# A change to a kernel

A Trainium2 kernel in raw Bass for eight cores. Each change is traced through the code before it is run; then its result is given, and at the end why.

## The inputs

From the reference program:

~~~python
kernel_name = 'mk_seq_preln_d1_jaxref_1024_f5beac'
def setup_inputs(seed: int = 0):
    np.random.seed(seed)
    _w = jnp.asarray
    def _L0_attn_setup():
        import jax, jax.numpy as jnp
        import numpy as np
        HEADS = 16
        key = jax.random.key(seed)
        k0, k1, k2, k3 = jax.random.split(key, 4)
        B, S, E, D = (4, 2048, 1024, 64)
        return {'x': jax.random.normal(k0, (B, S, E), dtype=jnp.float32), 'Wq': jax.random.normal(k1, (E, D), dtype=jnp.float32) * E ** (-0.5), 'Wk': jax.random.normal(k2, (E, D), dtype=jnp.float32) * E ** (-0.5), 'Wv': jax.random.normal(k3, (E, D), dtype=jnp.float32) * E ** (-0.5)}
    _L0_attn_in = _L0_attn_setup()
    def _L0_ffn_setup():
        import jax, jax.numpy as jnp
        import numpy as np
        DIM = 1024
        def _reference_tuple_inner(x, W_r, W_k, W_v, mu_r, mu_k):
            B, T, C = x.shape
            x_prev = jnp.concatenate([jnp.zeros((B, 1, C), x.dtype), x[:, :-1, :]], axis=1)
            xr = mu_r * x + (1.0 - mu_r) * x_prev
            xk = mu_k * x + (1.0 - mu_k) * x_prev
            r = jax.nn.sigmoid(jnp.einsum('btc,dc->btd', xr, W_r))
            k = jnp.einsum('btc,dc->btd', xk, W_k)
            k_act = jnp.square(jax.nn.relu(k))
            out = r * jnp.einsum('btc,dc->btd', k_act, W_v)
            new_state = x[:, -1, :]
            return (out, new_state)
        key = jax.random.key(seed)
        ks = jax.random.split(key, 6)
        B, T, C = (8, 2048, DIM)
        x = jax.random.normal(ks[0], (B, T, C), dtype=jnp.float32)
        s = 1.0 / np.sqrt(C)
        W_r = jax.random.uniform(ks[1], (C, C), jnp.float32, -s, s)
        W_k = jax.random.uniform(ks[2], (C, C), jnp.float32, -s, s)
        W_v = jax.random.uniform(ks[3], (C, C), jnp.float32, -s, s)
        mu_r = jax.random.uniform(ks[4], (C,), jnp.float32)
        mu_k = jax.random.uniform(ks[5], (C,), jnp.float32)
        return {'x': x, 'W_r': W_r, 'W_k': W_k, 'W_v': W_v, 'mu_r': mu_r, 'mu_k': mu_k}
    _L0_ffn_in = _L0_ffn_setup()
    _d = {
        "L0_attn_x": _L0_attn_in["x"],
        "L0_attn_Wq": _L0_attn_in["Wq"],
        "L0_attn_Wk": _L0_attn_in["Wk"],
        "L0_attn_Wv": _L0_attn_in["Wv"],
        "L0_ffn_W_r": _L0_ffn_in["W_r"],
        "L0_ffn_W_k": _L0_ffn_in["W_k"],
        "L0_ffn_W_v": _L0_ffn_in["W_v"],
        "L0_ffn_mu_r": _L0_ffn_in["mu_r"],
        "L0_ffn_mu_k": _L0_ffn_in["mu_k"],
    }
    _x0 = _d["L0_attn_x"]
    _d["L0_attn_x"] = jax.random.normal(jax.random.fold_in(jax.random.key(seed), 1), (4, 4096, 1024), dtype=_x0.dtype)
    del _x0
    return _d
~~~

## The kernel

This version passes the check below. Parts that the changes do not touch are left out, as marked.

~~~python
import numpy as np
from contextlib import ExitStack
import concourse.bass as bass
import concourse.mybir as mybir
from concourse.bass_utils import run_bass_kernel_spmd
F32 = mybir.dt.float32
BF16 = mybir.dt.bfloat16
AF = mybir.ActivationFunctionType
ALU = mybir.AluOpType
AX = mybir.AxisListType
S = 4096
C = 1024
D = 64
CT = 8
KT = 32
TT = 32
TOWN = 16
# ... lines 18 to 26 left out
FBLK = [1, 2, 3, 0]
LN2SEQ = [3] + list(range(4, 16)) + [0, 1, 2]
# ... lines 29 to 36 left out
def unit_counts(groups):
    units = [u for g in groups for u in g]
    ends = [sum(len(g) for g in groups[:n + 1]) for n in range(len(groups))]
    after = {}
    begun = 0
    ready = ends[0]
    credit = T_EXP[1024]
    for i in range(4, TT):
        for h in range(4):
            credit += T_PIECE
            if t_after(i, h) is not None:
                credit += T_TR
            if h == 2 and i % 4 == 1 and i > 5:
                credit += T_MX
            if h == 1 and i % 4 == 1 and i > 5:
                ready = ends[(i - 5) // 4]
            n = 0
            while begun < ready and credit >= 0:
                credit += T_FILL[units[begun][2]] - T_EXP[units[begun][2]]
                begun += 1
# ... lines 57 to 63 stand in the diff
        for n in range(4):
            groups[n].append((kt, 512 * n, 512))
    for kt in range(4, 8):
        groups[1].append((kt, 0, 1024))
    for kt in range(8, 12):
        groups[2].append((kt, 0, 1024))
    for kt in range(4, 12):
        groups[3].append((kt, 1024, 1024))
    for kt in range(12, 16):
        for i0 in (0, 1024):
            groups[3].append((kt, i0, 1024))
    for kt in range(16, 20):
        for i0 in (0, 1024):
            groups[4].append((kt, i0, 1024))
    for kt in range(16):
        groups[5].append((kt, 2048, 1024))
# ... lines 80 to 88 left out
def build_program():
    nc = bass.Bass("TRN2", target_bir_lowering=False)
    x_in = nc.dram_tensor("x_in", [2048, C], F32, kind="ExternalInput").ap()
    xt_in = nc.dram_tensor("xt_in", [TT, 128, C], F32, kind="ExternalInput").ap()
    wqkv_in = nc.dram_tensor("wqkv_in", [128, CT * 192], F32, kind="ExternalInput").ap()
# ... lines 94 to 111 left out
    for n, g in enumerate(groups):
        for u in g:
# ... lines 114 to 116 left out
            k_ = pieces.get(u[0], 0)
            ell_col.append(8 * u[0] + k_)
            pieces[u[0]] = k_ + 1
# ... lines 120 to 133 left out
    bank = 0
    for u in range(NU):
        if u >= NF2:
            f_of.append((u - NF2 + 2) % 3)
            f_off.append(0)
            continue
# ... lines 140 to 162 left out
    with ctx:
# ... lines 164 to 183 left out
        rstd2 = e(nc.sbuf_tensor("rstd2", [128, TOWN], F32))
        nmr2 = e(nc.sbuf_tensor("nmr2", [128, TOWN], F32))
# ... lines 186 to 198 left out
        wc_cm = [nc.sbuf_tensor("wqkvc", [128, CT, 194], BF16)]
        wqkvc, = opens(wc_cm)
        closes(wc_cm)
        vs = e(nc.sbuf_tensor("vs", [128, KT * D], BF16))
        xf_cm = [nc.sbuf_tensor("xf", [128, TOWN, D], F32)]
# ... lines 204 to 207 left out
        w_cm = [nc.sbuf_tensor("wqkvf", [128, CT, 192], F32),
                nc.sbuf_tensor("wqkvb", [128, CT, 192], BF16),
                nc.sbuf_tensor("x0f", [128, 4, C], F32)]
        wqkvf, wqkvb, x0f = opens(w_cm)
        closes(w_cm)
        x1_cm = [nc.sbuf_tensor("x1", [128, TOWN, C], F32)]
        x1, = [e(cm) for cm in x1_cm]
        r1a_cm = [nc.sbuf_tensor("xT", [128, TT, CT, 128], BF16)]
        xT, = opens(r1a_cm)
        closes(r1a_cm)
        r1b_cm = [nc.sbuf_tensor("wr", [128, 8, C], BF16),
                  nc.sbuf_tensor("wk", [128, 8, C], BF16),
                  nc.sbuf_tensor("wv2", [128, 8, C], BF16),
                  nc.sbuf_tensor("z1T", [128, 8, 1040], BF16)]
        wr, wk, wv2, z1T = [e(cm) for cm in r1b_cm]
        fold_cm = [nc.sbuf_tensor("fold", [128, 896], F32),
                   nc.sbuf_tensor("qq", [128, 4, 2, 128], BF16),
                   nc.sbuf_tensor("vt", [128, KT, D], BF16)]
        fold, qq, vt = opens(fold_cm)
        closes(fold_cm)
        r1c_cm = [nc.sbuf_tensor("xr", [128, 8, 512], BF16),
                  nc.sbuf_tensor("z1", [128, 2, C], BF16),
# ... lines 230 to 235 stand in the diff
        qk, Prot, junk = opens(r2a_cm)
        closes(r2a_cm)
        qk1, qk2 = qk[:, 0, :], qk[:, 1, :]
        r2b_cm = [nc.sbuf_tensor("dxk", [128, 2, 8, 512], BF16),
                  nc.sbuf_tensor("rr", [128, 4, C], BF16),
                  nc.sbuf_tensor("ka", [128, 8, 512], BF16),
                  nc.sbuf_tensor("tmp", [128, C], F32),
                  nc.sbuf_tensor("out_tok", [128, TOWN, D], F32),
                  nc.sbuf_tensor("rl", [128, 2, 1024], BF16)]
        dxk, rr, ka, tmp, out_tok, rl = [e(cm) for cm in r2b_cm]
        w8 = tmp[:, 0:512].rearrange("p (a d) -> p a d", d=D)
        od8 = tmp[:, 512:1024].rearrange("p (a d) -> p a d", d=D)
        F = [e(nc.psum_tensor(f"F{i}", [128, 1024], F32)) for i in range(2)]
        tx_cm = [nc.psum_tensor(f"tx{i}", [128, 8, 128], BF16) for i in range(2)]
        tx = opens(tx_cm)
        closes(tx_cm)
# ... lines 252 to 257 left out
        F.append(e(nc.psum_tensor("F2", [128, 1024], F32)))
        tb_cm = [nc.psum_tensor(f"tb{i}", [128, 8, 128], BF16) for i in range(2)]
        tb = opens(tb_cm)
        closes(tb_cm)
        tf_cm = [nc.psum_tensor(f"tf{i}", [128, 512], F32) for i in range(2)]
        tf = opens(tf_cm)
        closes(tf_cm)
        mxp = pj[3]
        mxt = mt[3][:, :, 0:256]
        acc = e(nc.psum_tensor("acc", [128, TOWN, D], F32))
        sem = lambda name: e(nc.semaphore(name))
        D_ID = sem("D_ID")
        D_W = sem("D_W")
        D_C = sem("D_C")
        D_XT = [sem(f"D_XT{s}") for s in range(len(NX))]
        D_R = [sem(f"D_R{t}") for t in range(TOWN)]
# ... lines 274 to 280 stand in the diff
        P_CS = sem("P_CS")
        V_W = sem("V_W")
        P_PR = sem("P_PR")
        V_ST = sem("V_ST")
        G_ST = sem("G_ST")
        V_E = sem("V_E")
        V_V = sem("V_V")
        P_T = sem("P_T")
        V_T = sem("V_T")
        P_MX = sem("P_MX")
        V_MX = sem("V_MX")
        P_S = sem("P_S")
        A_EXP = sem("A_EXP")
        V_VS = sem("V_VS")
        P_O = sem("P_O")
# ... lines 296 to 301 stand in the diff
        A_SD = sem("A_SD")
        A_Z1 = sem("A_Z1")
        P_T2 = sem("P_T2")
        V_T2 = sem("V_T2")
        A_T2 = sem("A_T2")
        G_C0 = sem("G_C0")
        V_D = sem("V_D")
        V_XR = sem("V_XR")
        V_XK = sem("V_XK")
        P_R = sem("P_R")
        A_SIG = sem("A_SIG")
        P_K = sem("P_K")
        A_RL = sem("A_RL")
        A_KA = sem("A_KA")
        P_F = sem("P_F")
        V_TMP = sem("V_TMP")
        V_Y = sem("V_Y")
        P_H = sem("P_H")
        V_H = sem("V_H")
        G_H = sem("G_H")
        block = e(nc.Block())
        def own_p(kt):
            return P0[:, kt, :] if kt < 16 else Prot[:, kt % 4, :]
        xt_of = [n for n, w in enumerate(NX) for _ in range(w)]
        xt_at = [sum(NX[:n]) for n in range(len(NX))]
# ... lines 327 to 340 stand in the diff
        for q in range(4):
# ... lines 342 to 348 stand in the diff
                         in_=wqkv_in).then_inc(D_W, 16)
            for i in range(2):
                sy.dma_start(out=x0f[:, i, :], in_=xt_in[i]).then_inc(D_XT[i], 16)
            sy.dma_start(out=identf[:, :], in_=id_in).then_inc(D_ID, 16)
            for i in range(2, 4):
                sy.dma_start(out=x0f[:, i, :], in_=xt_in[i]).then_inc(D_XT[i], 16)
            sy.dma_start(out=mu[:, :], in_=mu_in).then_inc(D_C, 16)
            sy.dma_start(out=hmask[:, :], in_=hmask_in).then_inc(D_C, 16)
            sy.dma_start(out=xh[:, :], in_=xh_in).then_inc(D_C, 16)
            for t_ in range(TOWN):
# ... lines 359 to 385 stand in the diff
                        sy.wait_ge(V_Y, 4 * q + j + 1 + h)
                        sy.dma_start(out=y_out[t_ * 128:(t_ + 1) * 128, cs],
                                     in_=x1[:, t_, cs]).then_inc(D_Y, 16)
            sy.wait_ge(D_Y, 16 * (TOWN + 2))
        @block.gpsimd
        def _(g):
            g.wait_ge(D_W, 16)
            for n, w in enumerate(NX):
                if n < 4:
                    continue
                i = xt_at[n]
                g.dma_start(out=xT[:, i:i + w, :, :].rearrange("p n a b -> p n (a b)"),
                            in_=xt_in[i:i + w].rearrange("n p c -> p n c")).then_inc(D_XT[n], 16)
            g.wait_ge(V_C, 1)
            for i in range(TT):
                g.wait_ge(V_ST, 3 * i + 3)
# ... lines 402 to 406 left out
            for t_ in range(TOWN):
                g.wait_ge(D_R[t_], 16)
                n = 4 * t_
                g.tensor_tensor(fold[:, 0:512], x1[:, t_, 0:512], x1[:, t_, 512:1024],
                                ALU.add).then_inc(G_XF, 1)
                g.wait_ge(G_XF, n + 1)
                g.tensor_tensor(fold[:, 512:768], fold[:, 0:256], fold[:, 256:512],
                                ALU.add).then_inc(G_XF, 1)
                g.wait_ge(G_XF, n + 2)
                g.tensor_tensor(fold[:, 768:896], fold[:, 512:640], fold[:, 640:768],
                                ALU.add).then_inc(G_XF, 1)
                g.wait_ge(G_XF, n + 3)
                g.tensor_tensor(xf[:, t_, :], fold[:, 768:832], fold[:, 832:896],
                                ALU.add).then_inc(G_XF, 1)
                if t_ == 4:
                    g.dma_start(out=wk[:, :, :].rearrange("p a b -> p (a b)"),
                                in_=wk_in).then_inc(D_WK, 16)
                if t_ == 8:
                    g.dma_start(out=wv2[:, :, :].rearrange("p a b -> p (a b)"),
                                in_=wv2_in).then_inc(D_WV2, 16)
            for i in (1, 2):
                a, b = LN2GRP[i]
                g.wait_ge(V_ST2, 7 * i + 6)
                g.wait_ge(R_ST2, i)
# ... lines 431 to 437 stand in the diff
            g.tensor_tensor(hs[:, 4:5], hs[:, 3:4], mhalf[:, 0:1], ALU.pow).then_inc(G_H, 1)
        @block.vector
        def _(v):
            v.memset(mhalf[:, :], -0.5).then_inc(V_C, 1)
            v.memset(onesb[:, :], 1.0).then_inc(V_C, 1)
            v.memset(dumb[:, :], 0.0).then_inc(V_C, 1)
            v.memset(onesf[:, :], 1.0).then_inc(V_C, 1)
            v.memset(wqkvc[:, :, 192:194], 1.0).then_inc(V_W, 1)
            v.wait_ge(D_W, 16)
            for h in range(2):
                v.tensor_copy(wqkvb[:, 4 * h:4 * h + 4, :],
                              wqkvf[:, 4 * h:4 * h + 4, :]).then_inc(V_W, 1)
            v.wait_ge(P_CS, 1)
            v.tensor_scalar(wmean[:, :], mxp[:, 0:192], RC, None, ALU.mult).then_inc(V_W, 1)
            v.wait_ge(V_W, 4)
            for h in range(2):
                v.tensor_tensor(wqkvc[:, 4 * h:4 * h + 4, 0:192], wqkvf[:, 4 * h:4 * h + 4, :],
                                bass.AP(wmean, 0, [[192, 128], [0, 4], [1, 192]]),
# ... lines 456 to 458 left out
            v.tensor_scalar(identc[:, :], identf[:, :], RC, None, ALU.mult).then_inc(V_C, 1)
            def stats(i):
# ... lines 461 to 464 left out
                v.tensor_scalar(nmean[:, i:i + 1], b[:, 192:193], -RC, None,
                                ALU.mult).then_inc(V_ST, 1)
                v.scalar_tensor_tensor(gj[:, i % 2, :], b[:, 256:384], EPS * C, identc[:, :],
                                       ALU.add, ALU.mult,
                                       accum_out=ssq[:, i:i + 1]).then_inc(V_ST, 1)
                v.wait_ge(V_ST, 3 * i + 2)
                v.scalar_tensor_tensor(vpe[:, i:i + 1], nmean[:, i:i + 1], nmean[:, i:i + 1],
                                       ssq[:, i:i + 1], ALU.mult, ALU.subtract,
                                       reverse1=True).then_inc(V_ST, 1)
            def qkv_evac(i):
# ... lines 475 to 477 left out
                v.tensor_scalar(qq[:, i % 4, :, :],
                                bass.AP(pj[i % 3], 0, [[512, 128], [0, 2], [1, 128]]),
                                rstd[:, i:i + 1], None, ALU.mult).then_inc(V_E, 1)
                v.tensor_scalar(vt[:, i, :], pj[i % 3][:, 128:192], rstd[:, i:i + 1], None,
                                ALU.mult).then_inc(V_V, 1)
# ... lines 483 to 491 left out
            for i in range(TT):
# ... lines 493 to 501 left out
                elif i % 4 >= 2:
# ... lines 503 to 510 left out
            for kt in range(KT):
# ... lines 512 to 517 left out
                v.tensor_scalar(vs[:, kt * D:(kt + 1) * D], vkt(kt),
                                rell[:, kt:kt + 1], None, ALU.mult).then_inc(V_VS, 1)
            def ln2_x1(s):
                t_ = LN2SEQ[s]
                v.wait_ge(D_R[t_], 16)
                v.wait_ge(G_XF, 4 * t_ + 4)
                v.tensor_tensor(
                    x1[:, t_, :], x1[:, t_, :],
                    bass.AP(out_tok, t_ * D, [[TOWN * D, 128], [0, 16], [1, D]]),
                    ALU.add).then_inc(V_X1, 1)
            def ln2_stats(i):
                a, b = LN2GRP[i]
                n = 7 * i
                o = out_tok[:, a:b, :]
# ... lines 532 to 536 left out
                v.scalar_tensor_tensor(w, xf[:, a:b, :], 0.125, o,
                                       ALU.mult, ALU.add).then_inc(V_ST2, 1)
                v.wait_ge(V_ST2, n + 1)
                v.scalar_tensor_tensor(od, bass.AP(so, a, [[TOWN, 128], [1, b - a], [0, D]]),
                                       -1.0 / D, o, ALU.mult, ALU.add).then_inc(V_ST2, 1)
                v.wait_ge(V_ST2, n + 3)
                v.tensor_tensor(w, w, od, ALU.mult).then_inc(V_ST2, 1)
# ... lines 544 to 546 left out
                v.scalar_tensor_tensor(vpe2[:, a:b], sp[:, a:b], 1.0 / D, vpe[:, a:b],
                                       ALU.mult, ALU.add).then_inc(V_ST2, 1)
                v.scalar_tensor_tensor(nmean2[:, a:b], so[:, a:b], -1.0 / D, nmean[:, a:b],
                                       ALU.mult, ALU.add).then_inc(V_ST2, 1)
            def ln2_shift(i):
                a, b = LN2GRP[i]
                if i == 0:
                    v.wait_ge(A_SD, 1)
                    v.reciprocal(rstd2[:, a:b], vpe2[:, a:b]).then_inc(R_ST2, 1)
                v.wait_ge(V_ST2, 7 * i + 7)
                v.wait_ge(R_ST2, i + 1)
                v.tensor_tensor(nmr2[:, a:b], nmean2[:, a:b], rstd2[:, a:b],
                                ALU.mult).then_inc(V_NM, 1)
            def mix_d(c0, w, o, q, n_d):
                v.tensor_tensor(dxk[:, q % 2, :, o:o + w], z1T[:, :, c0:c0 + w],
                                z1T[:, :, c0 - 1:c0 + w - 1], ALU.subtract).then_inc(V_D, 1)
                v.wait_ge(V_D, n_d)
            def mix_r(c0, w, o, q):
                for ct in range(CT):
# ... lines 566 to 572 stand in the diff
                v.wait_ge(V_XR, xr_n(q, 3))
                for ct in range(CT):
                    ins = v.scalar_tensor_tensor(
                        dxk[:, q % 2, ct, :], dxk[:, q % 2, ct, :], mu[:, 8 + ct:9 + ct],
                        z1T[:, ct, c0 - 1:c0 + 511], ALU.mult, ALU.add)
                    if ct == CT - 1 or q == 0:
# ... lines 579 to 586 stand in the diff
            def result(q, j):
                t_ = 4 * FBLK[q] + j
                v.wait_ge(P_F, 4 * q + j + 1)
                v.wait_ge(A_SIG, 4 * q + j + 1)
                if q or j:
                    v.wait_ge(V_Y, 4 * q + j)
                if 4 * q + j < 15:
                    v.tensor_tensor(tmp[:, :], f_unit("V", q, j)[:, :], rr[:, j, :],
                                    ALU.mult).then_inc(V_TMP, 1)
                    v.wait_ge(V_TMP, 4 * q + j + 1)
                    v.tensor_tensor(x1[:, t_, :], x1[:, t_, :], tmp[:, :],
                                    ALU.add).then_inc(V_Y, 1)
                else:
                    for h, cs in enumerate(LASTCS):
                        v.wait_ge(P_F, 16 + h)
                        v.tensor_tensor(tmp[:, cs], last_f(cs), rr[:, j, cs],
                                        ALU.mult).then_inc(V_TMP, 1)
                        v.wait_ge(V_TMP, 16 + h)
                        v.tensor_tensor(x1[:, t_, cs], x1[:, t_, cs], tmp[:, cs],
                                        ALU.add).then_inc(V_Y, 1)
            v.wait_ge(A_TOK, 1)
            v.wait_ge(G_XF, 4 * TOWN)
# ... lines 609 to 620 stand in the diff
            v.wait_ge(D_C, 48)
            v.wait_ge(A_T2, 1)
# ... lines 623 to 635 stand in the diff
                mix_k(q)
                if q == 1:
                    v.wait_ge(P_H, 3)
                    v.wait_ge(V_H, 3)
                    v.reduce_sum(hs[:, 0:2],
                                 tf[1][:, 0:16].rearrange("p (a b) -> p a b", b=8),
                                 axis=AX.X).then_inc(V_H, 1)
                    v.wait_ge(V_H, 4)
                    v.tensor_scalar(hs[:, 5:7], hs[:, 0:2], RC, None,
                                    ALU.mult).then_inc(V_H, 1)
                    v.wait_ge(V_H, 5)
                    v.tensor_tensor(hs[:, 2:3], hs[:, 5:6], hs[:, 5:6],
                                    ALU.mult).then_inc(V_H, 1)
                    v.wait_ge(V_H, 6)
                    v.scalar_tensor_tensor(hs[:, 3:4], hs[:, 6:7], EPS, hs[:, 2:3],
                                           ALU.add, ALU.subtract).then_inc(V_H, 1)
                if q == 0:
                    v.wait_ge(V_H, 1)
                    v.tensor_scalar(hx[:, 0:8], xh[:, :], hs[:, 7:8], None,
                                    ALU.add).then_inc(V_H, 1)
                    v.wait_ge(V_H, 2)
                    v.tensor_tensor(hx[:, 8:16], hx[:, 0:8], hx[:, 0:8],
                                    ALU.mult).then_inc(V_H, 1)
                    v.wait_ge(A_TOK, 3)
                    ln2_stats(1)
                    ln2_x1(5)
                    ln2_x1(6)
                    ln2_shift(1)
                    ln2_x1(7)
                    ln2_x1(8)
                    ln2_stats(2)
                    ln2_shift(2)
# ... lines 668 to 673 stand in the diff
                    v.wait_ge(G_H, 1)
                    v.tensor_scalar(hz[:, :], hx[:, 0:8], hs[:, 5:6], hs[:, 4:5],
                                    ALU.subtract, ALU.mult).then_inc(V_H, 1)
                    v.wait_ge(V_H, 8)
                    v.tensor_scalar(z1T[:, :, 15], hz[:, :], hmask[:, 0:1], None,
                                    ALU.mult).then_inc(V_H, 1)
                    v.wait_ge(V_H, 9)
                if q < 3:
                    if q == 0:
                        v.wait_ge(G_C0, 1)
                    if q >= 1:
                        v.wait_ge(P_K, 4 * q)
                    mix_half(q + 1, 0)
                    if q == 0:
                        result(q, 0)
                        result(q, 1)
# ... lines 690 to 694 left out
        def _(t):
            ident = identb[:, :]
            def gram(i, a=0, b=CT, first=True):
                for ct in range(a, b):
                    t.matmul(pj[i % 3][:, 256:384], xT[:, i, ct, :], xT[:, i, ct, :],
                             start=(first and ct == 0), stop=(ct == CT - 1),
                             skip_group_check=True)
            def proj(i, a=0, b=CT):
                for ct in range(a, b):
                    if i == 0 and ct % 4 == 0:
                        t.wait_ge(V_W, 5 + ct // 4)
                    ins = t.matmul(pj[i % 3][:, 0:193], xT[:, i, ct, :], wqkvc[:, ct, 0:193],
                                   start=False, stop=(ct == CT - 1), skip_group_check=True)
                if b == CT:
# ... lines 709 to 763 left out
            def out_mm(kt):
                t.wait_ge(V_VS, 3 * kt + 3)
                for i, t_ in enumerate(LN2OUT):
                    ins = t.matmul(acc[:, t_, :], own_p(kt)[:, t_ * 128:(t_ + 1) * 128],
                                   vs[:, kt * D:(kt + 1) * D],
# ... lines 769 to 772 left out
            begun = 0
            def scores(n):
                nonlocal begun
                for _ in range(n):
                    fill(begun)
                    begun += 1
# ... lines 779 to 784 left out
            for ct in range(CT):
                if ct % 4 == 0:
                    t.wait_ge(V_W, 2 + ct // 4)
                ins = t.matmul(mxp[:, 0:192], onesb[:, :], wqkvb[:, ct, :], start=(ct == 0),
                               stop=(ct == CT - 1), skip_group_check=True)
# ... lines 790 to 796 left out
            proj(1)
            t.wait_ge(V_C, 5)
            for i in range(2, 4):
                for h in range(4):
                    PR(i, h)
                    if t_after(i, h) is not None:
                        T(t_after(i, h))
            warm_up(12)
            T(1)
            warm_up(6)
            MX(0)
            for i in range(4, TT):
                for h in range(4):
                    PR(i, h)
                    if t_after(i, h) is not None:
                        T(t_after(i, h))
# ... lines 813 to 818 stand in the diff
            scores(NB - begun)
            t.wait_ge(V_MX, 8)
            for u_ in range(NB, NU):
                fill(u_)
                if u_ in out_after:
                    out_mm(out_after[u_])
            for kt in out_seq[len(out_after):]:
                out_mm(kt)
            t.wait_ge(A_EXP, NU)
            for kt in range(KT):
                for h in range(2):
                    ins = t.matmul(F[0][64 * h:64 * h + 64, 0:1],
                                   vs[:, kt * D:(kt + 1) * D],
                                   junkL[:, halo_unit[kt] % 3, 1054 - kt:1055 - kt],
                                   start=(kt == 0), stop=(kt == KT - 1),
                                   skip_group_check=True,
# ... lines 835 to 844 stand in the diff
            def f_free(*p):
                if f_at[p] >= 3:
                    kind, q, i = FSEQ[f_at[p] - 3]
                    if kind == "R":
                        t.wait_ge(A_SIG, 4 * q + i + 1)
                    elif kind == "K":
                        t.wait_ge(A_RL, 4 * q + i + 1)
                    else:
                        t.wait_ge(V_TMP, 4 * q + i + 1)
            def R(q, j):
# ... lines 855 to 867 stand in the diff
                                       wr[:, ct, hh * 512:(hh + 1) * 512],
                                       start=(ct == 0), stop=(ct == CT - 1),
                                       skip_group_check=True)
                ins.then_inc(P_R, 1)
            def K(q, k_):
                if q == 0 and k_ == 0:
                    t.wait_ge(D_WK, 16)
                else:
                    t.wait_ge(V_XK, xk_n(q) if q else 8)
                f_free("K", q, k_)
                f = f_unit("K", q, k_)
                for dd in range(2):
                    dt = 2 * k_ + dd
                    for ct in range(CT):
                        if q == 0 and k_ == 0 and dd == 0:
                            t.wait_ge(V_XK, ct + 1)
                        ins = t.matmul(f[:, dd * 512:(dd + 1) * 512],
                                       wk[:, ct, dt * 128:(dt + 1) * 128],
                                       dxk[:, q % 2, ct, :],
                                       start=(ct == 0), stop=(ct == CT - 1),
                                       skip_group_check=True)
                ins.then_inc(P_K, 1)
            def V(q, j):
# ... lines 891 to 894 left out
                if 4 * q + j == 15:
                    for cs in LASTCS:
                        for dt in range(CT):
                            ins = t.matmul(last_f(cs), ka[:, dt, j * 128:(j + 1) * 128],
                                           wv2[:, dt, cs],
                                           start=(dt == 0),
                                           stop=(dt == CT - 1), skip_group_check=True)
                        ins.then_inc(P_F, 1)
                    return
                for i in range(16):
                    dt, hh = i // 2, i % 2
                    if j == 0 and i % 4 == 0:
                        t.wait_ge(A_KA, 4 * q + dt // 2 + 1)
                    ins = t.matmul(f[:, hh * 512:(hh + 1) * 512],
                                   ka[:, dt, j * 128:(j + 1) * 128],
                                   wv2[:, dt, hh * 512:(hh + 1) * 512],
                                   start=(dt == 0), stop=(dt == CT - 1),
                                   skip_group_check=True)
                ins.then_inc(P_F, 1)
            def warm(n):
                for i in range(n):
# ... lines 916 to 935 stand in the diff
                    t.matmul(tf[1][:, 0:16], onesf[:, :], hx[:, :], start=True, stop=True,
                             skip_group_check=True).then_inc(P_H, 1)
        @block.scalar
        def _(sc):
            sc.wait_ge(V_C, 3)
            sc.activation(dumb[:, 1:2], dumb[:, 0:1], AF.Exp)
            for i in range(4):
                sc.wait_ge(D_XT[i], 16)
                sc.activation(xT[:, i, :, :].rearrange("p a b -> p (a b)"), x0f[:, i, :],
                              AF.Copy).then_inc(A_CX, 1)
            def exps(u_):
                kt, i0, w = units[u_]
                if u_ in mx_first:
                    sc.wait_ge(V_MX, mx_first[u_])
                if i0 == 0 and kt >= 20:
                    sc.wait_ge(P_O, out_pos[kt - 4] + 1)
                if i0 < 2048:
                    dst = own_p(kt)[:, i0:i0 + w]
                elif i0 == 2048:
# ... lines 955 to 957 left out
                sc.wait_ge(P_S, ps_after[u_])
                sc.activation(dst, F[f_of[u_]][:, f_off[u_]:f_off[u_] + w], AF.Exp, bias=negm[:, kt:kt + 1],
                              accum_out=ellp[:, ell_col[u_]:ell_col[u_] + 1]
                              ).then_inc(A_EXP, 1)
            for u_ in range(NU):
                exps(u_)
            sc.activation(dumb[:, 2:3], dumb[:, 0:1], AF.Sqrt)
            sc.wait_ge(P_O, KT)
            sc.activation(out_tok[:, 3:8, :], acc[:, 3:8, :], AF.Copy).then_inc(A_TOK, 1)
            sc.wait_ge(P_O, KT + 1)
            sc.activation(out_tok[:, 8:16, :], acc[:, 8:16, :], AF.Copy).then_inc(A_TOK, 1)
            sc.activation(out_tok[:, 0:3, :], acc[:, 0:3, :], AF.Copy).then_inc(A_TOK, 1)
            def ln2_apply(s):
                t_ = LN2SEQ[s]
                sc.wait_ge(V_X1, vx1_n(s))
                sc.wait_ge(V_NM, ln2_grp(t_) + 1)
                if s == 3:
                    sc.wait_ge(P_T2, 1)
# ... lines 976 to 986 stand in the diff
                    sc.wait_ge(V_TMP, 4 * (q - 1) + j + 1)
                sc.activation(rr[:, j, :], f_unit("R", q, j)[:, :], AF.Sigmoid).then_inc(A_SIG, 1)
            def relu_sq(q, k_):
                sc.wait_ge(P_K, 4 * q + k_ + 1)
                sc.activation(rl[:, k_ % 2, :], f_unit("K", q, k_)[:, :], AF.Relu).then_inc(A_RL, 1)
                if q >= 1 and k_ == 0:
                    sc.wait_ge(P_F, 4 * q)
                sc.wait_ge(A_RL, 4 * q + k_ + 1)
                sc.activation(ka[:, 2 * k_:2 * k_ + 2, :].rearrange("p a b -> p (a b)"),
                              rl[:, k_ % 2, :], AF.Square).then_inc(A_KA, 1)
# ... lines 997 to 1039 stand in the diff
    x = np.ascontiguousarray(np.asarray(L0_attn_x, dtype=np.float32))
    Wq = np.asarray(L0_attn_Wq, dtype=np.float32)
    Wk = np.asarray(L0_attn_Wk, dtype=np.float32)
    Wv = np.asarray(L0_attn_Wv, dtype=np.float32)
    Wr = np.asarray(L0_ffn_W_r, dtype=np.float32)
    Wkf = np.asarray(L0_ffn_W_k, dtype=np.float32)
    Wvf = np.asarray(L0_ffn_W_v, dtype=np.float32)
    mur = np.asarray(L0_ffn_mu_r, dtype=np.float32)
    muk = np.asarray(L0_ffn_mu_k, dtype=np.float32)
    def rows(w):
        n = w.shape[1]
        return np.ascontiguousarray(w.reshape(8, 128, n).transpose(1, 0, 2).reshape(128, 8 * n))
    wqkv = rows(np.concatenate([Wq, Wk, Wv], axis=1))
    wr, wk, wv2 = rows(Wr.T), rows(Wkf.T), rows(Wvf.T)
    mu_sb = np.ascontiguousarray(
        np.concatenate([mur.reshape(8, 128).T, muk.reshape(8, 128).T], axis=1))
# ... lines 1056 to 1060 left out
    for c in range(8):
# ... lines 1062 to 1065 left out
        xt = np.ascontiguousarray(
            xp.reshape(TT, 128, CT, 128).transpose(0, 3, 2, 1)).reshape(TT, 128, C)
# ... lines 1068 to 1082 left out
~~~

## The check

Each version is built for the chip and then run in the instruction-level simulator with its race detector on. The run must end, and the outputs must be finite and agree with the reference within bounds. A version can fail by a data race, a semaphore race, a deadlock, NaN or inf, wrong values, a read of memory that it has not written, or a refusal by the build. The simulator fills memory that was never written with NaN and refuses most reads of bytes that still belong to an earlier tile.

## Change 1, to the kernel above

~~~diff
--- before.py
+++ after.py
@@ -57,7 +57,7 @@
                 n += 1
             credit = min(credit, T_EXP[1024])
             after[i, h] = n
-    return after, begun
+    return after, begun + 3
 def unit_order():
     groups = [[], [], [], [], [], [], [], []]
     for kt in range(4):
@@ -230,6 +230,7 @@
                   nc.sbuf_tensor("z1k", [128, C], BF16),
                   nc.sbuf_tensor("fill1", [128, 448], F32)]
         xr, z1, z1k, _f1 = [e(cm) for cm in r1c_cm]
+        oz = _f1[:, 0:D]
         r2a_cm = [nc.sbuf_tensor("qk", [128, 2, S], BF16),
                   nc.sbuf_tensor("Prot", [128, 4, 2048], BF16),
                   nc.sbuf_tensor("junk", [128, 3, 1024], BF16)]
@@ -274,7 +275,6 @@
         D_WR = sem("D_WR")
         D_WK = sem("D_WK")
         D_WV2 = sem("D_WV2")
-        D_T2 = [sem(f"D_T2{i}") for i in range(2)]
         D_Y = sem("D_Y")
         A_CX = sem("A_CX")
         V_C = sem("V_C")
@@ -296,6 +296,7 @@
         A_TOK = sem("A_TOK")
         G_XF = sem("G_XF")
         V_X1 = sem("V_X1")
+        V_ZK = sem("V_ZK")
         V_ST2 = sem("V_ST2")
         R_ST2 = sem("R_ST2")
         V_NM = sem("V_NM")
@@ -327,14 +328,14 @@
         def vkt(kt):
             return vt[:, kt, :]
         c_blk = lambda q: 16 + 512 * (FBLK[q] % 2)
-        xr_n = lambda q, j: 8 + j if q == 0 else 2 * q + 10 + j // 2
+        xr_n = lambda q, j: 8 * j + 8 if q == 0 else 2 * q + 31 + j // 2
         xk_n = lambda q: 8 + q
         LN2GRP = [(3, 8), (8, 16), (0, 3)]
         ln2_grp = lambda t_: 0 if 3 <= t_ < 8 else 1 if t_ >= 8 else 2
         x1_n = lambda q, j: 2 + 4 * q + j
-        NP2 = 3
-        X1SEQ = [1, 0, 2, 3, 4]
-        vx1_n = lambda s: (X1SEQ.index(s) if s < 5 else s) + 1
+        ln2_tile = lambda s: LN2SEQ[s] if s < 16 else 3
+        X1SEQ = [1, 2, 3, 4, 0]
+        vx1_n = lambda s: s if 1 <= s < 13 else s + 1 if s else 13
         LASTCS = [slice(0, 512), slice(512, 768), slice(768, 1024)]
         last_f = lambda cs: tf[0][:, 0:256] if cs.start == 768 else f_unit("V", 3, 3)[:, cs]
         FSEQ = []
@@ -342,7 +343,6 @@
             FSEQ += [(kind, q, i) for kind in "RKV" for i in range(4)]
         f_at = {p: i for i, p in enumerate(FSEQ)}
         f_unit = lambda *p: F[f_at[p] % 3]
-        t2_n = lambda s: 16 * ((s - NP2) // 2 + 1)
         @block.sync
         def _(sy):
             sy.dma_start(out=wqkvf[:, :, :].rearrange("p a b -> p (a b)"),
@@ -359,27 +359,7 @@
                 sy.wait_ge(P_O, out_pos[t_] + 1)
                 sy.dma_start(out=x1[:, t_, :],
                              in_=x_in[t_ * 128:(t_ + 1) * 128, :]).then_inc(D_R[t_], 16)
-            for s in range(NP2, 5):
-                c0 = 16 + 128 * (LN2SEQ[s] % 8)
-                sy.wait_ge(A_Z1, s + 1)
-                sy.dma_start_transpose(out=z1T[:, :, c0:c0 + 128],
-                                       in_=z1[:, s % 2, :]).then_inc(D_T2[s % 2], 16)
             for q in range(4):
-                if q < 3:
-                    for j in range(4):
-                        s = x1_n(q + 1, j) - 1
-                        t_ = LN2SEQ[s] if s < 16 else 3
-                        c0 = 16 + 128 * (t_ % 8)
-                        if s < 16:
-                            sy.wait_ge(A_Z1, s + 1)
-                        else:
-                            sy.wait_ge(D_T2[s % 2], t2_n(s - 2))
-                        if q >= 1:
-                            sy.wait_ge(V_XK, xk_n(q - 1))
-                        sy.dma_start_transpose(
-                            out=z1T[:, :, c0:c0 + 128],
-                            in_=z1[:, s % 2, :] if s < 16 else z1k[:, :]
-                            ).then_inc(D_T2[s % 2], 16)
                 for j in range(4):
                     t_ = 4 * FBLK[q] + j
                     for h, cs in enumerate(LASTCS if 4 * q + j == 15 else [slice(0, C)]):
@@ -431,7 +411,7 @@
                 g.tensor_tensor(rstd2[:, a:b], vpe2[:, a:b],
                                 bass.AP(mhalf, 0, [[2, 128], [0, b - a]]),
                                 ALU.pow).then_inc(R_ST2, 1)
-            g.wait_ge(D_T2[0], t2_n(4))
+            g.wait_ge(A_T2, 4)
             g.wait_ge(V_XK, xk_n(0))
             g.tensor_copy(z1T[:, :, 15:16], z1T[:, :, 1039:1040]).then_inc(G_C0, 1)
             g.wait_ge(V_H, 7)
@@ -566,7 +546,7 @@
                     ins = v.scalar_tensor_tensor(
                         xr[:, ct, o:o + w], dxk[:, q % 2, ct, o:o + w], mu[:, ct:ct + 1],
                         z1T[:, ct, c0 - 1:c0 + w - 1], ALU.mult, ALU.add)
-                    if ct == CT - 1 or q == 0 and o == 0:
+                    if ct == CT - 1 or q == 0:
                         ins.then_inc(V_XR, 1)
             def mix_k(q):
                 c0 = c_blk(q)
@@ -579,8 +559,7 @@
                         ins.then_inc(V_XK, 1)
             def mix_half(q, h):
                 c0 = c_blk(q) + 256 * h
-                for s in (x1_n(q, 2 * h) - 1, x1_n(q, 2 * h + 1) - 1):
-                    v.wait_ge(D_T2[s % 2], t2_n(s))
+                v.wait_ge(A_T2, x1_n(q, 2 * h + 1) - 1)
                 mix_d(c0, 256, 256 * h, q, 3 + 2 * q + h)
                 v.wait_ge(P_R, 4 * (q - 1) + 2 * h + 2)
                 mix_r(c0, 256, 256 * h, q)
@@ -609,12 +588,18 @@
             ln2_stats(0)
             ln2_x1(X1SEQ[0])
             ln2_shift(0)
+            v.wait_ge(V_NM, 1)
+            v.tensor_scalar(oz[:, :], out_tok[:, 3, :], rstd2[:, 3:4], nmr2[:, 3:4],
+                            ALU.mult, ALU.add).then_inc(V_ZK, 1)
+            v.wait_ge(V_ZK, 1)
+            v.wait_ge(D_R[3], 16)
+            v.scalar_tensor_tensor(z1k[:, :].rearrange("p (a b) -> p a b", b=D),
+                                   x1[:, 3, :].rearrange("p (a b) -> p a b", b=D),
+                                   rstd2[:, 3:4], bass.AP(_f1, 0, [[448, 128], [0, 16], [1, D]]),
+                                   ALU.mult, ALU.add).then_inc(V_ZK, 1)
             ln2_x1(X1SEQ[1])
             v.wait_ge(P_H, 2)
             v.tensor_copy(hs[:, 7:8], F[0][:, 0:1]).then_inc(V_H, 1)
-            ln2_x1(X1SEQ[2])
-            ln2_x1(X1SEQ[3])
-            ln2_x1(X1SEQ[4])
             v.wait_ge(P_T2, 2)
             v.tensor_copy(z1T[:, :, c_blk(0) - 1:c_blk(0)],
                           tx[0][:, :, 127:128]).then_inc(V_T2, 1)
@@ -623,13 +608,15 @@
             v.wait_ge(V_T2, 1)
             mix_d(c_blk(0), 128, 0, 0, 1)
             mix_r(c_blk(0), 128, 0, 0)
+            ln2_x1(X1SEQ[2])
+            ln2_x1(X1SEQ[3])
             v.wait_ge(A_T2, 2)
             mix_d(c_blk(0) + 128, 128, 128, 0, 2)
             mix_r(c_blk(0) + 128, 128, 128, 0)
-            v.wait_ge(D_T2[1], t2_n(3))
+            v.wait_ge(A_T2, 3)
             mix_d(c_blk(0) + 256, 128, 256, 0, 3)
             mix_r(c_blk(0) + 256, 128, 256, 0)
-            v.wait_ge(D_T2[0], t2_n(4))
+            v.wait_ge(A_T2, 4)
             mix_d(c_blk(0) + 384, 128, 384, 0, 4)
             mix_r(c_blk(0) + 384, 128, 384, 0)
             for q in range(4):
@@ -668,6 +655,8 @@
                 if q == 1:
                     for s in range(9, 13):
                         ln2_x1(s)
+                    v.wait_ge(V_ZK, 2)
+                    ln2_x1(0)
                 if q == 2:
                     for s in range(13, 16):
                         ln2_x1(s)
@@ -813,6 +802,7 @@
                     if h == 2 and i % 4 == 1 and i > 5:
                         MX((i - 5) // 4)
                     scores(n_after[i, h])
+            scores(2)
             T(15)
             scores(1)
             MX(7)
@@ -835,10 +825,17 @@
                                    tile_position=(0, 64 * h))
                     if kt == KT - 1:
                         ins.then_inc(P_H, 1)
-            def T2(s, n, to):
-                t.wait_ge(A_Z1, n)
+            def T2(s, to):
+                if s == 0:
+                    t.wait_ge(V_ZK, 2)
+                elif s < 16:
+                    t.wait_ge(A_Z1, s)
+                if s >= 4:
+                    t.wait_ge(A_T2, s - 2)
+                if s == 9:
+                    t.wait_ge(V_H, 4)
                 for ct in range(CT):
-                    src = (z1k[:, ct * 128:(ct + 1) * 128] if s == 0
+                    src = (z1k[:, ct * 128:(ct + 1) * 128] if s in (0, 16)
                            else z1[:, s % 2, ct * 128:(ct + 1) * 128])
                     ins = t.transpose(to[:, ct, :], src, ident)
                 ins.then_inc(P_T2, 1)
@@ -855,13 +852,13 @@
                 if q == 0 and j == 0:
                     t.wait_ge(D_WR, 16)
                     t.wait_ge(V_H, 1)
-                else:
+                elif q:
                     t.wait_ge(V_XR, xr_n(q, j))
                 f_free("R", q, j)
                 f = f_unit("R", q, j)
                 for ct in range(CT):
-                    if q == 0 and j == 0:
-                        t.wait_ge(V_XR, ct + 1)
+                    if q == 0:
+                        t.wait_ge(V_XR, 8 * j + ct + 1)
                     for hh in range(2):
                         ins = t.matmul(f[:, hh * 512:(hh + 1) * 512],
                                        xr[:, ct, j * 128:(j + 1) * 128],
@@ -916,20 +913,34 @@
                     t.matmul(F[1][:, 0:512], ident, qk2[:, 0:512], start=True, stop=True,
                              skip_group_check=True)
             warm(11)
-            T2(1, 1, tx[1])
+            T2(1, tx[1])
             warm(1)
-            T2(0, 2, tx[0])
+            T2(0, tx[0])
             warm(2)
             t.wait_ge(A_TOK, 3)
-            T2(2, 3, tb[0])
+            T2(2, tb[0])
             warm(1)
+            T2(3, tb[1])
             for q in range(4):
+                n = x1_n(q + 1, 0) - 1
                 for j in range(4):
                     R(q, j)
+                    if q == 0 and j == 0:
+                        T2(4, tb[0])
+                if q in (1, 2):
+                    T2(n, tb[n % 2])
+                    T2(n + 1, tb[(n + 1) % 2])
                 for k_ in range(4):
                     K(q, k_)
+                    if q in (1, 2) and k_ in (1, 2):
+                        T2(n + 1 + k_, tb[(n + 1 + k_) % 2])
+                if q == 0:
+                    T2(n, tb[n % 2])
+                    T2(n + 1, tb[(n + 1) % 2])
                 for j in range(4):
                     V(q, j)
+                    if q == 0 and j < 2:
+                        T2(n + 2 + j, tb[(n + 2 + j) % 2])
                 if q == 0:
                     t.wait_ge(V_C, 2)
                     t.wait_ge(V_H, 3)
@@ -976,11 +987,18 @@
                 elif s == 4:
                     sc.wait_ge(P_T2, 3)
                 elif s > 4:
-                    sc.wait_ge(D_T2[s % 2], t2_n(s - 2))
-                sc.activation(z1k[:, :] if s == 0 else z1[:, s % 2, :], x1[:, t_, :],
+                    sc.wait_ge(P_T2, s - 1)
+                sc.activation(z1[:, s % 2, :], x1[:, t_, :],
                               AF.Identity,
                               bias=nmr2[:, t_:t_ + 1],
                               scale=rstd2[:, t_:t_ + 1]).then_inc(A_Z1, 1)
+            def z_move(s):
+                c0 = 16 + 128 * (ln2_tile(s) % 8)
+                sc.wait_ge(P_T2, s + 1 if s > 1 else 1)
+                if s >= 9:
+                    sc.wait_ge(V_XK, xk_n((s - 9) // 4))
+                sc.activation(z1T[:, :, c0:c0 + 128], (tx[1] if s == 1 else tb[s % 2])[:, :, :],
+                              AF.Copy).then_inc(A_T2, 1)
             def sig(q, j):
                 sc.wait_ge(P_R, 4 * q + j + 1)
                 if q >= 1:
@@ -997,43 +1015,56 @@
             sc.wait_ge(V_ST2, 6)
             sc.activation(vpe2[:, 3:8], vpe2[:, 3:8], AF.Sqrt).then_inc(A_SD, 1)
             ln2_apply(1)
-            ln2_apply(0)
-            sc.wait_ge(P_T2, 1)
-            sc.activation(z1T[:, :, c_blk(0):c_blk(0) + 128], tx[1][:, :, :],
-                          AF.Copy).then_inc(A_T2, 1)
+            z_move(1)
             ln2_apply(2)
             ln2_apply(3)
-            sc.wait_ge(P_T2, 3)
-            sc.activation(z1T[:, :, c_blk(0) + 128:c_blk(0) + 256], tb[0][:, :, :],
-                          AF.Copy).then_inc(A_T2, 1)
+            z_move(2)
+            z_move(3)
             ln2_apply(4)
             sc.activation(dumb[:, 3:4], dumb[:, 0:1], AF.Sigmoid)
             for q in range(4):
-                for j in range(4):
-                    sig(q, j)
-                nx = [x1_n(q + 1, j) - 1 for j in range(4)] if q < 3 else []
+                n = x1_n(q + 1, 0) - 1
                 if q == 0:
+                    sig(q, 0)
+                    z_move(4)
+                    sig(q, 1)
+                    sig(q, 2)
+                    sig(q, 3)
                     relu_sq(q, 0)
                     relu_sq(q, 1)
-                    ln2_apply(nx[0])
-                    ln2_apply(nx[1])
+                    ln2_apply(n)
+                    ln2_apply(n + 1)
                     relu_sq(q, 2)
                     relu_sq(q, 3)
-                    ln2_apply(nx[2])
-                    ln2_apply(nx[3])
-                    continue
-                if nx:
-                    ln2_apply(nx[0])
-                relu_sq(q, 0)
-                if nx:
-                    ln2_apply(nx[1])
-                relu_sq(q, 1)
-                if nx:
-                    ln2_apply(nx[2])
-                relu_sq(q, 2)
-                if nx and nx[3] < 16:
-                    ln2_apply(nx[3])
-                relu_sq(q, 3)
+                    z_move(n)
+                    ln2_apply(n + 2)
+                    z_move(n + 1)
+                    ln2_apply(n + 3)
+                    z_move(n + 2)
+                    z_move(n + 3)
+                elif q < 3:
+                    sig(q, 0)
+                    sig(q, 1)
+                    ln2_apply(n)
+                    sig(q, 2)
+                    ln2_apply(n + 1)
+                    sig(q, 3)
+                    z_move(n)
+                    z_move(n + 1)
+                    relu_sq(q, 0)
+                    ln2_apply(n + 2)
+                    relu_sq(q, 1)
+                    z_move(n + 2)
+                    if n + 3 < 16:
+                        ln2_apply(n + 3)
+                    relu_sq(q, 2)
+                    z_move(n + 3)
+                    relu_sq(q, 3)
+                else:
+                    for j in range(4):
+                        sig(q, j)
+                    for k_ in range(4):
+                        relu_sq(q, k_)
     return nc
 def kernel(L0_attn_x, L0_attn_Wq, L0_attn_Wk, L0_attn_Wv,
            L0_ffn_W_r, L0_ffn_W_k, L0_ffn_W_v, L0_ffn_mu_r, L0_ffn_mu_k):
~~~

### Trace

1. The diff, hunk by hunk:
 - `unit_counts` returns `begun + 3`, which feeds `NF2`.
 - `oz` names `_f1[:, 0:D]`, in `fill1`.
 - `D_T2` goes and `V_ZK` comes.
 - `xr_n`, `X1SEQ` and `vx1_n` are renumbered; `ln2_tile` is added; `NP2` and `t2_n` go.
 - SP loses every DMA transpose and the waits on `A_Z1`, `D_T2` and `V_XK`.
 - GpSimd waits on `A_T2` ≥ 4.
 - `mix_r` increments per `ct` throughout q=0; `mix_half` waits on `A_T2`.
 - Vector makes `oz` and `z1k`, and its `ln2_x1` calls move.
 - PE gains `scores(2)` and runs `T2` for s=0..16 into `tx`/`tb`.
 - ACT gains `z_move`, with a new order per q.

2. Unit counts. The PE now starts the loop's units plus 2 plus 1, which is begun + 3. The lines that turn the return value into `NF2`, and the body of `fill`, are left out. The printed part is consistent: three more units returned, and three more begun before the tail `scores(NB - begun)`.

3. `V_X1` numbering. Vector's order is s=1, 2, 3, 4, then 5..8 (q=0), 9..12 and 0 (q=1), 13..15 (q=2). `vx1_n` gives 1..12 for those s, 13 for s=0, and 14..16 for 13..15. Each matches.

4. `z1k` data. Are `rstd2`, `nmr2` and `out_tok` ready? `v.wait_ge(V_NM, 1)` follows `ln2_shift(0)`, and `A_TOK` ≥ 1 was waited for earlier. `oz` = out·rstd + nmr; `z1k` = x·rstd + oz, using x1 tile 3 before its in-place add. That add now comes after `v.wait_ge(V_ZK, 2)`. The views are [128,16,64] on all sides. Placement: xT is 65,536 B, while r1b is 65,792 B and ends beyond it. From there fold+qq+vt take 9,728 B, while `z1k` starts at 12,288 and `fill1` at 14,336. These buffers therefore miss fold, qq and vt.

5. `V_XR`. At q=0 there are 4×8 = 32 increments. R(0,j) waits 8j+ct+1, and `mix_k(0)` waits xr_n(0,3) = 32. At q=1 the halves give 33 and 34, and 2·1+31+j//2 gives the same.

6. `P_T2` and `A_T2`. PE order is T2(1), T2(0), T2(2), T2(3), T2(4), ..., so T2(s) is the (s+1)th for s ≥ 2 and T2(1) is the first. `z_move` waits for exactly that. `z_move(s)` is the s-th `A_T2`. For s ≥ 4, `ln2_apply(s)` waits `P_T2` ≥ s−1, which is T2(s−2), the previous reader of that `z1` slot. T2(s) waits `A_T2` ≥ s−2, the previous reader of that `tb` bank.

7. PSUM layout. F0 and F1 take banks 0–3. `tx` shares banks 4–5 with F2. `tb[0]`, `tf[0]` and acc tiles 0–7 share bank 6; `tb[1]`, `tf[1]` and acc tiles 8–15 share bank 7. T2(2) and T2(3) follow `t.wait_ge(A_TOK, 3)`. R(0,2) into F2 waits `V_XR` ≥ 17, which Vector raises after `v.wait_ge(A_T2, 1)` and `V_T2`, so both `tx` readers have finished.

8. `z1T` overwrites. `z_move(8)` replaces column 527, which mix 0 reads as its halo. ACT passed `relu_sq(0, ·)` first, and K(0,0) waits `V_XK` up to 8. `z_move(16)` replaces column 527 again, while `mix_k(2)` reads it; the explicit wait reaches only 9. It follows `relu_sq(2, 2)`, whose K(2,·) waits `V_XK` 10. Closed by that chain.

9. Could q=0 deadlock? ACT: sig0, z4, sig1–3, relu0, relu1, apply5, apply6, relu2, relu3, z5, apply7, z6, apply8, z7, z8. PE: R0, T2(4), R1–3, K0–3, T2(5), T2(6), V0, T2(7), V1, T2(8), V2, V3. apply5..8 need x1(5)..(8), issued by Vector before `mix_half(1, 0)`. That call needs `A_T2` ≥ 6, from T2(6) before V0. Each wait has an earlier producer; no cycle shows.

10. Bank 7 after V3. At q=0 the PE runs `t.wait_ge(V_C, 2)`, `t.wait_ge(V_H, 3)`, then `t.matmul(tf[1][:, 0:16], ...)`. The last writer of bank 7 was T2(7) into `tb[1]`, and its reader is `z_move(7)` on ACT. Does the PE know that read is over?
 - T2(8) waits `A_T2` ≥ 6 and `A_Z1` ≥ 8. apply8 stands before z7 on ACT, so neither covers z7.
 - V(0,2) has index 10 and frees FSEQ[7], K(0,3): `A_RL` ≥ 4, before z5.
 - V(0,3) has index 11 and frees FSEQ[8], V(0,0): `V_TMP` ≥ 1. Vector reaches `result(0, 0)` after `mix_half(1, 0)`, which waited `A_T2` ≥ x1_n(1,1)−1 = 6. That is z6, not z7.
 - `V_H` ≥ 3 is the square of `hx`, made before any of this.
 - The A_KA waits in V need only `A_KA` ≤ 4, ahead of z5.

 `A_T2` ≥ 7 is first required by T2(9), which comes after this matmul. Four opening lines of `V` are left out, so a wait there cannot be excluded, but no printed line supplies one.

11. Do the bytes overlap? `tf[1][:, 0:16]` in fp32 is bytes 0–63 of bank 7 on 128 partitions. `z_move(7)` reads all 2,048 bytes of `tb[1]`. This is a write against an unfinished read of the same bytes. The Trainium skill, on PSUM, says that TensorE writing while ScalarE reads one bank × quadrant raises a collision, and calls for semaphore guarding by bank. V2 and V3 likely give z7 time in practice, but that is timing, not order.

12. The other side of that borrow is guarded: `if s == 9: t.wait_ge(V_H, 4)` holds T2(9) until Vector has read `tf[1]`. At the end, `tf[0]` in V(3,3) follows R(3,·), behind `mix_half(3, 1)`'s `A_T2` ≥ 16, so `z_move(16)` is done.

13. Weighing. Numbering, values, aliasing and progress all close. One pair stays open: the halo-sum matmul into `tf[1]` against ACT's `z_move(7)` read of `tb[1]`, with `A_T2` known only to 6. A detector that follows semaphores should report this whatever the timing. The forecast is a data race in PSUM bank 7; the main doubt is whether elapsed time hides it.

Verdict before the run: it fails with a data race (chance of passing: 17 in 100).

### Result

The version failed with a data race.

~~~text
PsumBankConflict: PSUM bank conflict (core 0): PE WRITE(tf1) and the earlier Activation READ(tb1) both use PSUM bank 7, partitions 0-31, and nothing orders them: the earlier instruction is Activation instruction #174 and engine PE is only synchronized with Activation instructions through #173.
Prior Instruction I-4551 : ACT Activation out=[dt.bfloat16@z1T_set+272:[[8320, 128], [1040, 8], [1, 128]]] in=[dt.bfloat16@tb1_set:[[1024, 128], [1, 1024]], 0, 1, 0] func=ActivationFunctionType.Copy  update:S[A_T2]++1
Current Instruction I-3434 :  PE Matmult out=[dt.float32@tf1_set:[[512, 128], [1, 16]]] in=[dt.float32@hx_set:[[16, 128], [1, 16]], dt.float32@onesf_set:[[128, 128], [1, 128]]] start_tensor_calc=True stop_tensor_calc=True tile_size=(128, 128) tile_position=(0, 0)  update:S[P_H]++1
~~~

## Trying a fix

Step 10 found this fault: the PE WRITE is the halo-sum matmul into tf[1]. Activation #174, with S[A_T2]++1, is z_move(7) reading tb[1], one past the known #173. The matmul needs A_T2 at 7 in front of it.

~~~diff
--- before.py
+++ after.py
@@ -943,4 +943,5 @@
                         T2(n + 2 + j, tb[(n + 2 + j) % 2])
                 if q == 0:
+                    t.wait_ge(A_T2, 7)
                     t.wait_ge(V_C, 2)
                     t.wait_ge(V_H, 3)
~~~

z_move(7) makes the seventh A_T2 increment, so the matmul now follows its read. It needs T2(7), issued before V(0,1), and apply8, whose inputs precede mix_half(1, 0); nothing there waits for this matmul, so no cycle arises. T2(9) already guards the next use of bank 7, and tf[0] follows z_move(16). The remaining risk is a second fault that this one hid, likely at a later transpose or in the left-out lines. Chance of passing: 88 in 100.

The patched version passed the check.

The pass confirms that ordering the halo-sum matmul after the seventh copy closes the reported pair and deadlocks nothing; the patched version was not run on a chip. It cures the fault with the smallest sufficient count, since `z_move(8)` reads bank 6. It gives up any overlap of that matmul, and of PE work queued behind it, with `z_move(7)`.

## Why change 1 failed

The deciding rule, from the message and the Trainium skill's PSUM page, is that two engines' accesses to one bank and quadrant must be ordered, under whatever tensor names they are made.

In the first kernel the printed lines put no transpose in `tb[1]`: it used `tx[1]`, `tx[0]` and `tb[0]`, then DMA transposes. The halo matmul therefore had no ACT copy out of `tb[1]` to wait for.

A chip is exposed too: the page has a TensorE write meeting a ScalarE read raise an error, and colliding readers mostly get wrong data, if the two overlap. That overlap on a chip is not run.

The trace in hindsight. Step 10 decided it, with step 11 confirming the shared bytes.

One false detail in step 10: "`A_T2` ≥ 7 is first required by T2(9)". R(1,2) comes before T2(9) on the PE and waits `V_XR` ≥ 34, an increment that `mix_half(1, 1)` makes after its wait for `A_T2` ≥ x1_n(1,3) − 1 = 8. It still comes after the halo matmul, so the finding stands.

The left-out opening lines of `V` were the open doubt; the message shows that they supply no wait for z7. The patched version's pass supports steps 2 and 9, which rested partly on unseen lines: unit counts and progress hold in the simulator.

To carry over. When PE transposes replace DMA transposes and rotate through PSUM banks that a small matmul borrows under another name, check that matmul's waits against the last copy out of each borrowed bank, not only the next transpose's wait.
